# A change to a kernel

A Trainium2 kernel in raw Bass. Each change is traced through the code before it is run; then its result is given, and at the end why.

## The inputs

From the reference program:

~~~python
kernel_name = 'mk_xattn_ffn_d1_seqx_r2_db2d44'
~~~

The reference program's inputs, by name, type and shape:

~~~text
x: float32 [32, 512, 512]
ctx_1024: float32 [32, 512, 512]
L0_xattn_Wq: float32 [512, 512]
L0_xattn_bq: float32 [512]
L0_xattn_Wk: float32 [512, 512]
L0_xattn_bk: float32 [512]
L0_xattn_Wv: float32 [512, 512]
L0_xattn_bv: float32 [512]
L0_ffn_gate_weight: float32 [8, 512]
L0_ffn_ln_gamma: float32 [512]
L0_ffn_ln_beta: float32 [512]
L0_ffn_wi: float32 [8, 512, 2048]
L0_ffn_wo: float32 [8, 2048, 512]
L0_ffn_conf_w1: float32 [256, 512]
L0_ffn_conf_b1: float32 [256]
L0_ffn_conf_w2: float32 [1, 256]
L0_ffn_conf_b2: float32 [1]
L0_ffn_comp_w: float32 [1, 512]
L0_ffn_comp_b: float32 [1]
~~~

## The kernel

This version passes the check below. Parts that the changes do not touch are left out, as marked.

~~~python
import concourse.bass as bass
import numpy as np
from concourse import mybir
from contextlib import ExitStack
P = 128
BATCH, SEQ, DIM = 32, 512, 512
ROWT = SEQ // P
CB = DIM // P
EXPERTS, INNER = 8, 2048
CAPACITY = 2 * (4 * 1024) // EXPERTS
SLOTS = EXPERTS * CAPACITY
META = 8
ROW = DIM + META
# ... lines 14 to 18 left out
ISTEPS = INNER // P
# ... lines 20 to 56 left out
class Chain:
    def __init__(self, engine, sem, per):
        self.engine, self.sem, self.per = engine, sem, per
    def begin(self, round_, done=0):
        self.base, self.n = round_ * self.per, done
    def step(self, ins):
        self.n += 1
        ins.then_inc(self.sem, 1)
        return self.n
    def wait(self, n=None):
        self.engine.wait_ge(self.sem, self.base + (self.n if n is None else n))
    def end(self):
        assert self.n == self.per, (self.n, self.per)
def wait(engine, sem, value):
    if not isinstance(value, int) or value > 0:
        engine.wait_ge(sem, value)
def xattn_moe_kernel(nc, x, ctx_in, wq, wk, wv, bq, bk, bv, gate, gamma, beta, wi, wo, out):
    f32, f32r, bf16 = mybir.dt.float32, mybir.dt.float32r, mybir.dt.bfloat16
    i32, u32 = mybir.dt.int32, mybir.dt.uint32
# ... lines 76 to 86 left out
    slots = nc.dram_tensor("slots", [SLOTS, ROW], f32, kind="Internal").ap()
    outer = ExitStack()
    with outer:
        def sem(name):
            return outer.enter_context(nc.semaphore(name))
        eye = outer.enter_context(nc.sbuf_tensor("eye", [P, P], f32))
        gam, bet = (outer.enter_context(nc.sbuf_tensor(n, [P, CB], f32)) for n in ("gam", "bet"))
        w_raw = [outer.enter_context(nc.sbuf_tensor(f"w_raw{i}", [P, 2, 1024], f32)) for i in (0, 1)]
        raw_in = [sem(f"raw_in{i}") for i in (0, 1)]
        with ExitStack() as mem:
            def sb(name, shape, dt=f32):
                return mem.enter_context(nc.sbuf_tensor(name, shape, dt))
            def pb(name, shape):
                return mem.enter_context(nc.psum_tensor(name, shape, f32))
# ... lines 101 to 108 left out
            token = sb("token", [P, ROWT])
            iota8 = sb("iota8", [P, ROWT, EXPERTS])
            gate_t = sb("gate_t", [P, CB, EXPERTS])
# ... lines 112 to 117 stand in the diff
            bias16 = sb("bias16", [16, 3, 4, 8])
            running = sb("running", [P, EXPERTS])
# ... lines 120 to 126 left out
            def residual(b):
                return c_fold[:].rearrange("p a t n -> p (a t) n") if last_sequence(b) else x_res[:]
            re_buf = [sb(f"re{i}", [P, DIM]) for i in (0, 1)]
            s1, s2 = ([sb(f"{n}_{i}", [P, 2, 4, P]) for i in (0, 1)] for n in ("s1", "s2"))
            tri32, ones32 = s2[0][:, 0, 0], s2[0][:, 0, 1]
# ... lines 132 to 135 left out
            real_in = sb("real_in", [16, 3, 2, 4, 8])
            real_t = sb("real_t", [16, 2, 4, 4, 8])
# ... lines 138 to 146 stand in the diff
            st = [sb(f"st{i}", [P, ROWT]) for i in range(11)]
            q_scale, q_bias = sb("q_scale", [P, ROWT]), sb("q_bias", [P, ROWT])
            tt = [sb(f"tt{i}", [P, ROWT]) for i in range(6)]
            logit, over, e_over, cand, picked = (sb(n, [P, ROWT, EXPERTS]) for n in ("logit", "over", "e_over", "cand", "picked"))
            onehot = sb("onehot", [P, ROWT, EXPERTS], bf16)
            top = sb("top", [P, ROWT])
            first = sb("first", [P, ROWT])
            denom = sb("denom", [P, ROWT])
# ... lines 155 to 161 stand in the diff
            SETUP_DMAS = 15
# ... lines 163 to 166 left out
            setup_v = sem("setup_v")
# ... lines 168 to 170 left out
            slots_clear = sem("slots_clear")
            x_loaded, c_loaded, res_loaded = sem("x_loaded"), sem("c_loaded"), sem("res_loaded")
            last_res_loaded = sem("last_res_loaded")
            real_left, real_back = sem("real_left"), sem("real_back")
            real_loaded, real_stored = sem("real_loaded"), sem("real_stored")
            base_stored, scattered = sem("base_stored"), sem("scattered")
            sums1 = sem("sums1")
            stat1 = sem("stat1")
            q_ready = sem("q_ready")
            qf_ready, cf_ready = sem("qf_ready"), sem("cf_ready")
            f1_mm, f1_ev = sem("f1_mm"), sem("f1_ev")
            f2_mm, re_ready, conv = sem("f2_mm"), sem("re_ready"), sem("conv")
# ... lines 183 to 194 stand in the diff
            with nc.Block() as block:
                @block.sync
                def _(sp):
# ... lines 198 to 203 left out
                    def batch(b, back, ahead):
# ... lines 205 to 265 left out
                    with sp.Fori(1, BATCH - 2) as b:
                        batch(b, True, True)
                    batch(BATCH - 2, True, False)
                    batch(BATCH - 1, True, False)
                    sp.wait_ge(qf_ready, BATCH * 2)
                    sp.wait_ge(cf_ready, BATCH * 2)
                    for k in range(2):
                        load_weights(sp, w_raw, raw_in, wi, wo, 0, k)
                    store(BATCH - 1)
                    sp.wait_ge(base_stored, 16 * BATCH)
                    sp.wait_ge(scattered, 64 * BATCH)
                @block.tensor
                def _(pe):
                    pe.wait_ge(fwd_in, 16)
                    def dft(b, folded, ready, first_unit):
                        pe.wait_ge(ready, b * 2 + 2)
                        for u in range(4):
# ... lines 283 to 287 left out
                            for eo in range(2):
                                for t in range(2):
                                    last = nc.tensor.matmul(ps[:, eo * 256:eo * 256 + 256],
# ... lines 291 to 293 left out
                    def project(b, k, slots=(0, 1)):
# ... lines 295 to 303 left out
                        for s in slots:
                            for c in range(CB):
                                for n, (spec, w) in enumerate(terms):
                                    last = nc.tensor.matmul(pair[k % 2][:, s, :],
# ... lines 308 to 312 left out
                    def inverse(b, t):
                        if t == 0:
                            pe.wait_ge(ham, b * HAM + HAM_O)
                            pe.wait_ge(real_stored, b * 16 + 16)
                            wait(pe, route, b * ROUTE)
                        for tile, ps in ((0, even_ps), (1, odd_ps)):
                            if t:
                                pe.wait_ge(unfold, b * UNF + (2 if tile == 0 else 4))
                            for s in range(2):
                                last = nc.tensor.matmul(ps[:], inv[:, tile, s, t * P:(t + 1) * P],
# ... lines 323 to 337 stand in the diff
                        if t == 0:
                            pe.wait_ge(unfold, b * UNF + UNF)
                        for c in range(CB):
                            last = nc.tensor.matmul(even_ps[:, t * EXPERTS:(t + 1) * EXPERTS], x_tok_t[t % 2][:, c, :],
# ... lines 342 to 348 stand in the diff
                                last = nc.tensor.matmul(o, ones[:], onehot[:, u, :], start=(u == 0),
# ... lines 350 to 352 left out
                        last.then_inc(rank_mm, 1)
# ... lines 354 to 356 left out
                    project(0, 0)
# ... lines 358 to 408 stand in the diff
                        act.wait_ge(consts_in, 16 * SETUP_DMAS)
                        for n in range(2):
                            nc.scalar.activation(kv_raw[:, n], kv_raw[:, n], ACT.Copy, scale=memory_scale()).then_inc(scaled, 1)
# ... lines 412 to 414 left out
                    def row_sum(b, t, src, into, ready, read, sums, unused):
                        if t == 0:
                            act.wait_ge(*ready)
                            wait(act, *read)
                        if t > 1:
                            act.wait_ge(sums, b * SUMS + t - 1)
                        nc.scalar.activation(unused[t % 2][:], src[:, t, 0:DIM], ACT.Copy,
                                             accum_out=into[:, t:t + 1]).then_inc(sums, 1)
                    def square_sum(b, t, src, neg, into, mean, sums, unused):
                        if t == 0:
                            act.wait_ge(*mean)
                        act.wait_ge(sums, b * SUMS + 4 + t - 1)
                        nc.scalar.activation(unused[t % 2][:], src[:, t, 0:DIM], ACT.Square, bias=neg[:, t:t + 1],
                                             accum_out=into[:, t:t + 1]).then_inc(sums, 1)
                    def sum_x(b, t):
# ... lines 430 to 443 stand in the diff
                            nc.scalar.activation(q_rows[:, t, :], x_in[:, t, :], ACT.Identity, bias=q_bias[:, t:t + 1],
                                                 scale=q_scale[:, t:t + 1]).then_inc(q_ready, 1)
                    def spectra(b, spec, first_unit, free, between):
                        for u in range(4):
                            act.wait_ge(f1_mm, b * 8 + first_unit + u + 1)
# ... lines 449 to 456 stand in the diff
                        nc.scalar.activation(c_high[:], c_spec[:], ACT.Copy).then_inc(c_split, 1)
                    def real_parts(b, k):
                        tile, which = PROJ[k]
                        act.wait_ge(f2_mm, b * 6 + k + 1)
                        if k == 0:
                            wait(act, real_loaded, b * 16)
                        if tile == 0:
# ... lines 464 to 482 stand in the diff
                            if t < 2:
                                wait(act, logit_mm, b * 4)
                            else:
                                act.wait_ge(logit_mm, b * 4 + t - 1)
# ... lines 487 to 499 stand in the diff
                    q_of(0)
# ... lines 501 to 548 stand in the diff
                    s1c = Chain(pool, stat1, STAT1)
                    s2c = Chain(pool, stat2, STAT2)
                    rc = Chain(pool, real_step, REAL)
                    ts, tv = nc.gpsimd.tensor_scalar, nc.gpsimd.tensor_tensor
# ... lines 553 to 559 stand in the diff
                    def mean_of(c, b, sums, total, neg):
                        pool.wait_ge(sums, b * SUMS + 4)
                        c.begin(b)
                        c.step(tv(neg[:], total[:], k["minus_inv_dim"], ALU.mult))
                    def stats1(b):
                        c = s1c
                        pool.wait_ge(sums1, b * SUMS + SUMS)
# ... lines 567 to 576 left out
                        c.step(tv(e, e, k["one"], ALU.add)); c.wait()
                        c.step(tv(s, e, k["minus_one"], ALU.pow)); c.wait()
                        for _ in range(MAP_STEPS):
                            c.step(tv(u, s, k["r_map"], ALU.mult))
                            c.step(tv(v, k["one"], s, ALU.subtract)); c.wait()
                            c.step(tv(s, u, v, ALU.mult)); c.wait()
                        c.step(tv(s, s, k["strength"], ALU.mult)); c.wait()
                        c.step(tv(s, s, k["rest"], ALU.add)); c.wait()
                        c.step(tv(rs, s, pos[:], ALU.mult)); c.wait()
# ... lines 586 to 597 stand in the diff
                        c.step(tv(rstd, a, k["minus_half"], ALU.pow)); c.wait()
                        c.step(tv(r2, rstd, rstd, ALU.mult)); c.wait()
                        c.step(tv(v2, var, r2, ALU.mult)); c.wait()
                        c.step(tv(v2, v2, k["eps"], ALU.add)); c.wait()
                        c.step(tv(n2, v2, k["minus_half"], ALU.pow)); c.wait()
                        c.step(tv(a2, rstd, n2, ALU.mult))
                        c.step(tv(s1_, rstd, k["one"], ALU.add)); c.wait()
# ... lines 605 to 607 left out
                    def real_bins(b):
# ... lines 609 to 614 left out
                        for which, to in ((1, real_u), (2, real_p)):
# ... lines 616 to 632 left out
                            c.step(tv(real_v[:], real_t[:, :, 0], real_t[:, :, 1], ALU.add))
                            c.step(tv(real_t[:, :, 2], real_t[:, :, 2], real_t[:, :, 3], ALU.add)); c.wait()
                            c.step(tv(to[:], real_v[:], real_t[:, :, 2], ALU.add))
                            if which == 1:
# ... lines 637 to 662 stand in the diff
                        mean_of(s2c, b, sums2, sum2, neg2)
                    mean1(0)
                    stats1(0)
# ... lines 666 to 686 stand in the diff
                        wait(dve, f1_mm, users)
                        for eo, op in ((0, ALU.add), (1, ALU.subtract)):
                            v.tensor_tensor(dst[:, eo], src[:, 0:2], src[:, 2:4], op).then_inc(ready, 1)
# ... lines 690 to 693 left out
                    def context_low(b):
                        dve.wait_ge(c_split, b * 2 + 1)
                        v.tensor_tensor(c_low[:], c_spec[:], c_high[:].bitcast(f32), ALU.subtract).then_inc(c_split, 1)
# ... lines 697 to 709 left out
                    for n, (high, low) in enumerate(((w_kh, w_kl), (w_vh, w_vl))):
                        v.tensor_tensor(low[:], kv_raw[:, n], high[:].bitcast(f32), ALU.subtract).then_inc(w_split, 1)
                    dve.wait_ge(w_split, 2)
                    context_low(0)
# ... lines 714 to 719 stand in the diff
                        dve.wait_ge(re_ready, b * 6 + k + 1)
                        tile, which = PROJ[k]
                        dst = s1[tile] if which == 0 else s2[which - 1]
                        re = re_buf[k % 2][:].rearrange("p (h l e) -> p h l e", h=2, l=2)
                        im = pair[k % 2][:, 1, :].rearrange("p (h l e) -> p h l e", h=2, l=2)
                        a_b, d_c = dst[:, :, 0:2, :], down(dst, 3)
                        wy_re, xz_re, wy_im, xz_im = re[:, :, 0], re[:, :, 1], im[:, :, 0], im[:, :, 1]
                        v.tensor_tensor(a_b[:, 0], wy_re, xz_im, ALU.subtract).then_inc(conv, 1)
                        v.tensor_tensor(a_b[:, 1], xz_re, wy_im, ALU.add).then_inc(conv, 1)
                        v.tensor_tensor(d_c[0], wy_re, xz_im, ALU.add).then_inc(conv, 1)
                        v.tensor_tensor(d_c[1], wy_im, xz_re, ALU.subtract).then_inc(conv, 1)
# ... lines 731 to 739 left out
                    def hamilton(b, k, between=None):
                        products(b, k)
                        if between:
                            between()
                        sums(b, k)
# ... lines 745 to 762 left out
                    def back_to_parts(b, tile):
                        hc.wait()
                        r = r_spec[:, tile].rearrange("p s (h l) e -> p s h l e", h=2)
                        s = s1[tile]
                        d_c = down(s, 3)
                        both = bass.AP(d_c[0].tensor, d_c[0].offset, [list(d_c[0].ap[0]), [4 * P, 2], [-P, 2], [1, P]])
# ... lines 769 to 784 stand in the diff
                        dve.wait_ge(inv_mm, b * 4 + 2 * t + 2)
                        uc.wait(n)
                        uc.step(v.tensor_tensor(lo, lo, odd_ps[:], ALU.add))
# ... lines 788 to 810 stand in the diff
                        ro.step(v.tensor_tensor(running[:], running[:], odd_ps[:, ROWT * EXPERTS:(ROWT + 1) * EXPERTS], ALU.add))
                        ro.step(v.tensor_tensor(picked[:], cand[:], onehot[:], ALU.mult)); ro.wait()
# ... lines 813 to 867 stand in the diff
    sp.dma_start(raw[:, 0].rearrange("p (c n) -> p c n", c=CB),
                 wi[bass.ds(e, 1), :, k * 256:(k + 1) * 256].rearrange("a (c p) n -> p (a c) n", p=P)
                 ).then_inc(raw_in[k % 2], 16)
    sp.dma_start(raw[:, 1].rearrange("p (c n) -> p c n", c=2),
                 wo[bass.ds(e, 1), k * 256:(k + 1) * 256, :].rearrange("a (c p) n -> p (a c) n", p=P)
                 ).then_inc(raw_in[k % 2], 16)
def experts(nc, outer, slots, eye, gam, bet, w_raw, raw_in, wi, wo, out):
    f32, f32r, u32 = mybir.dt.float32, mybir.dt.float32r, mybir.dt.uint32
    ALU, ACT = mybir.AluOpType, mybir.ActivationFunctionType
    def sem(name):
        return outer.enter_context(nc.semaphore(name))
    with ExitStack() as mem:
        def sb(name, shape, dt=f32):
            return mem.enter_context(nc.sbuf_tensor(name, shape, dt))
        def pb(name, shape):
            return mem.enter_context(nc.psum_tensor(name, shape, f32))
# ... lines 884 to 908 left out
        with nc.Block() as block:
# ... lines 910 to 957 left out
            def _(pe):
                def turn(e, g, c):
                    n = group(e, g)
                    pe.wait_ge(normed_ready, n * GT + GT)
                    wait(pe, tv_ready, n * CB + c - 1)
                    for t in range(GT):
                        last = nc.tensor.transpose(tr_ps[c % 2][:, t * P:(t + 1) * P], normed[:, t, c * P:(c + 1) * P], eye[:])
                    last.then_inc(tr_mm, 1)
# ... lines 966 to 1038 left out
                def residual(e, g):
                    n = group(e, g)
                    wait(act, mixed_ready, n * GT)
                    for t in range(GT):
                        nc.scalar.activation(res[:, t, :], got[g][:, t, 0:DIM], ACT.Identity,
                                             bias=got[g][:, t, DIM + 5:DIM + 6],
                                             scale=got[g][:, t, DIM + 4:DIM + 5]).then_inc(res_ready, 1)
# ... lines 1046 to 1146 left out
~~~

## The check

Each version is built for the chip and then run in the instruction-level simulator with its race detector on. The run must end, and the outputs must be finite and agree with the reference within bounds. A version can fail by a data race, a semaphore race, a deadlock, NaN or inf, wrong values, a read of memory that it has not written, or a refusal by the build. The simulator fills memory that was never written with NaN and refuses most reads of bytes that still belong to an earlier tile.

## Change 1, to the kernel above

~~~diff
--- before.py
+++ after.py
@@ -112,6 +112,7 @@
             gate_b = sb("gate_b", [P, CB, EXPERTS])
             gate_g = sb("gate_g", [P, CB, EXPERTS])
             gate_c = sb("gate_c", [P, EXPERTS])
+            gate_m = sb("gate_m", [P, EXPERTS])
             values = dict(minus_half=-0.5, half=0.5, minus_one=-1.0, zero=0.0, one=1.0, eps=EPS, dim=float(DIM), seq=float(SEQ),
                           inv_dim=1.0 / DIM, minus_inv_dim=-1.0 / DIM, inv_e=float(np.exp(-1.0)), r_map=R_MAP, strength=0.1, rest=1.0 - 0.1 * 0.5)
             const = {n: sb(n, [P, ROWT]) for n in values}
@@ -138,9 +139,8 @@
             real_u = sb("real_u", [16, 2, 4, 8])
             real_v = sb("real_v", [16, 2, 4, 8])
             real_p = sb("real_p", [16, 2, 4, 8])
-            rows = sb("rows", [P, ROWT, ROW])
-            x_tok = sb("x_tok", [P, ROWT, DIM])
-            empty = x_tok[:].rearrange("p t n -> p (t n)")[:, 0:ROW].rearrange("p (o n) -> p o n", o=1)
+            rows = [sb(f"rows{i}", [P, ROWT, ROW]) for i in (0, 1)]
+            empty = rows[1][:, 0:1, :]
             x_tok_t = [sb(f"x_tok_t{i}", [P, CB, P]) for i in (0, 1)]
             sum1, sum2, square1, square2, neg1, neg2 = (sb(n, [P, ROWT]) for n in ("sum1", "sum2", "square1", "square2", "neg1", "neg2"))
             unused = [[sb(f"unused{i}{j}", [P, DIM], bf16) for j in (0, 1)] for i in (0, 1)]
@@ -155,7 +155,7 @@
             rank = sb("rank", [P, ROWT])
             far = sb("far", [P, ROWT])
             slot_f = sb("slot_f", [P, ROWT])
-            slot_i = sb("slot_i", [P, ROWT], i32)
+            slot_i = [sb(f"slot_i{i}", [P, ROWT], i32) for i in (0, 1)]
             pair = [pb(f"pair{i}", [P, 2, 512]) for i in (0, 1)]
             xt_ps = [pb(f"xt_ps{i}", [P, 512]) for i in (0, 1)]
             even_ps, odd_ps = pb("even_ps", [P, 512]), pb("odd_ps", [P, 512])
@@ -183,12 +183,14 @@
             ham = sem("ham")
             inv_mm, unfold = sem("inv_mm"), sem("unfold")
             sums2, stat2 = sem("sums2"), sem("stat2")
-            tok_ready, base_ready = sem("tok_ready"), sem("base_ready")
+            base_ready = sem("base_ready")
             g_mm, g_ev, logit_mm = sem("g_mm"), sem("g_ev"), sem("logit_mm")
             route, exp_done, rank_mm = sem("route"), sem("exp_done"), sem("rank_mm")
             real_step = sem("real_step")
-            SUMS, STAT1, STAT2, CONV, HAM, UNF, ROUTE, REAL = 8, 46, 12, 24, 54, 8, 16, 27
+            SUMS, STAT1, STAT2, CONV, HAM, UNF, ROUTE, REAL = 8, 46, 12, 24, 54, 8, 17, 27
             HAM_E, HAM_O = 27, 54
+            SETUP = 14
+            TILE_DONE = (3, 7, 4, 8)
             PROJ = [(0, 0), (0, 1), (0, 2), (1, 0), (1, 1), (1, 2)]
             def seq(v, b):
                 return v[bass.ds(b, 1), :, :].rearrange("a (t p) n -> p (a t) n", p=P)
@@ -323,15 +325,15 @@
                                                         r_spec[:, tile, s].rearrange("p c e -> p (c e)"),
                                                         start=(s == 0), stop=(s == 1))
                             last.then_inc(inv_mm, 1)
-                    def turn(b, t, f1_done):
-                        pe.wait_ge(tok_ready, b * 4 + t + 1)
+                    def turn(b, p, t, f1_done):
+                        pe.wait_ge(unfold, b * UNF + TILE_DONE[t])
                         if t < 2:
                             pe.wait_ge(f1_ev, f1_done)
                         else:
                             pe.wait_ge(g_ev, b * 4 + t - 1)
                         for c in range(CB):
                             last = nc.tensor.transpose(xt_ps[t % 2][:, c * P:(c + 1) * P],
-                                                       x_tok[:, t, c * P:(c + 1) * P], eye[:])
+                                                       rows[p][:, t, c * P:(c + 1) * P], eye[:])
                         last.then_inc(g_mm, 1)
                     def logits(b, t):
                         pe.wait_ge(g_ev, b * 4 + t + 1)
@@ -342,7 +344,7 @@
                                                     gate_g[:, c, :], start=(c == 0), stop=(c == CB - 1))
                         last.then_inc(logit_mm, 1)
                     def ranks(b):
-                        pe.wait_ge(route, b * ROUTE + 6)
+                        pe.wait_ge(route, b * ROUTE + 7)
                         for t in range(ROWT + 1):
                             o = odd_ps[:, t * EXPERTS:(t + 1) * EXPERTS]
                             for u in range(t):
@@ -358,51 +360,59 @@
                     pe.wait_ge(setup_v, 11)
                     for c in range(CB):
                         last = nc.tensor.matmul(even_ps[:, 0:EXPERTS], ones32, gate_b[:, c, :], start=(c == 0), stop=(c == CB - 1))
+                    for c in range(CB):
+                        last = nc.tensor.matmul(odd_ps[:, 0:EXPERTS], ones32, gate_g[:, c, :], start=(c == 0), stop=(c == CB - 1))
                     last.then_inc(setup_mm, 1)
                     pe.wait_ge(w_split, 2)
                     project(0, 1)
-                    pe.wait_ge(setup_v, 12)
+                    pe.wait_ge(setup_v, SETUP)
                     project(0, 2)
-                    def batch(b, back, ahead):
+                    def batch(b, p, back, ahead):
                         project(b, 3)
                         if back:
                             inverse(b - 1, 0)
                         project(b, 4)
                         if back:
                             inverse(b - 1, 1)
+                        project(b, 5)
                         if ahead:
                             dft(b + 1, c_fold, cf_ready, 0)
                             dft(b + 1, q_fold, qf_ready, 4)
-                        project(b, 5)
-                        router(b - 1, b * 8 + (16 if ahead else 8), back, ahead)
-                    def router(b, f1_done, back, ahead):
+                        router(b - 1, 1 - p, b * 8 + (16 if ahead else 8), back, ahead)
+                    def router(b, p, f1_done, back, ahead):
                         if ahead:
                             project(b + 2, 0, (0,))
                         if back:
-                            turn(b, 0, f1_done)
-                            turn(b, 1, f1_done)
+                            turn(b, p, 0, f1_done)
+                            turn(b, p, 1, f1_done)
                         if ahead:
                             project(b + 2, 0, (1,))
                         if back:
                             for t in range(2):
                                 logits(b, t)
-                                turn(b, t + 2, f1_done)
-                        if ahead:
-                            project(b + 2, 1)
+                                turn(b, p, t + 2, f1_done)
+                        if ahead:
+                            project(b + 2, 1, (0,))
                         if back:
                             logits(b, 2)
                             logits(b, 3)
                         if ahead:
+                            project(b + 2, 1, (1,))
                             project(b + 2, 2)
                         if back:
                             ranks(b)
-                    batch(0, False, True)
-                    with pe.Fori(1, BATCH - 1) as b:
-                        batch(b, True, True)
-                    batch(BATCH - 1, True, False)
+                    batch(0, 0, False, True)
+                    batch(1, 1, True, True)
+                    batch(2, 0, True, True)
+                    with pe.Fori(3, BATCH - 3, 2) as b:
+                        batch(b, 1, True, True)
+                        batch(b + 1, 0, True, True)
+                    batch(BATCH - 3, 1, True, True)
+                    batch(BATCH - 2, 0, True, True)
+                    batch(BATCH - 1, 1, True, False)
                     inverse(BATCH - 1, 0)
                     inverse(BATCH - 1, 1)
-                    router(BATCH - 1, BATCH * 8, True, False)
+                    router(BATCH - 1, 1, BATCH * 8, True, False)
                 @block.scalar
                 def _(act):
                     def scale_weights():
@@ -430,14 +440,10 @@
                         row_sum(b, t, x_in, sum1, (x_loaded, b * 16 + 16), (stat1, b * STAT1), sums1, unused[0])
                     def square_x(b, t):
                         square_sum(b, t, x_in, neg1, square1, (stat1, b * STAT1 + 1), sums1, unused[0])
-                    def sum_x2(b, t):
-                        row_sum(b, t, rows, sum2, (unfold, b * UNF + UNF), (stat2, b * STAT2), sums2, unused[1])
-                    def square_x2(b, t):
-                        square_sum(b, t, rows, neg2, square2, (stat2, b * STAT2 + 1), sums2, unused[1])
-                    def all_tiles(b, *steps):
-                        for step in steps:
-                            for t in range(ROWT):
-                                step(b, t)
+                    def sum_x2(b, p, t):
+                        row_sum(b, t, rows[p], sum2, (unfold, b * UNF + UNF), (stat2, b * STAT2), sums2, unused[1])
+                    def square_x2(b, p, t):
+                        square_sum(b, t, rows[p], neg2, square2, (stat2, b * STAT2 + 1), sums2, unused[1])
                     def q_of(b):
                         act.wait_ge(stat1, b * STAT1 + STAT1)
                         for t in range(ROWT):
@@ -449,8 +455,8 @@
                             if u == 0:
                                 wait(act, *free)
                             nc.scalar.activation(spec[:, u, :], xt_ps[u % 2][:], ACT.Copy).then_inc(f1_ev, 1)
-                            for step, b_ in between:
-                                step(b_, u)
+                            for step, *of in between:
+                                step(*of, u)
                     def context_high(b):
                         act.wait_ge(f1_ev, b * 8 + 4)
                         wait(act, f2_mm, b * 6)
@@ -464,19 +470,12 @@
                             nc.scalar.activation(real_row[0:1, which], pair[k % 2][0:1, :, :], ACT.Copy)
                         wait(act, conv, b * CONV + (k - 1) * 4)
                         nc.scalar.activation(re_buf[k % 2][:], pair[k % 2][:, 0, :], ACT.Copy).then_inc(re_ready, 1)
-                    def tokens(b):
+                    def base_of(b, p):
                         act.wait_ge(stat2, b * STAT2 + STAT2)
-                        wait(act, logit_mm, b * 4)
-                        act.wait_ge(slots_clear, 64)
                         for t in range(ROWT):
-                            nc.scalar.activation(x_tok[:, t, :], rows[:, t, 0:DIM], ACT.Identity,
-                                                 bias=rows[:, t, DIM + 3:DIM + 4],
-                                                 scale=rows[:, t, DIM + 2:DIM + 3]).then_inc(tok_ready, 1)
-                    def base_of(b):
-                        for t in range(ROWT):
-                            nc.scalar.activation(residual(b)[:, t, :], rows[:, t, 0:DIM], ACT.Identity,
-                                                 bias=rows[:, t, DIM + 5:DIM + 6],
-                                                 scale=rows[:, t, DIM + 4:DIM + 5]).then_inc(base_ready, 1)
+                            nc.scalar.activation(residual(b)[:, t, :], rows[p][:, t, 0:DIM], ACT.Identity,
+                                                 bias=rows[p][:, t, DIM + 5:DIM + 6],
+                                                 scale=rows[p][:, t, DIM + 4:DIM + 5]).then_inc(base_ready, 1)
                     def token_blocks(b, tiles):
                         for t in tiles:
                             act.wait_ge(g_mm, b * 4 + t + 1)
@@ -487,13 +486,26 @@
                             nc.scalar.activation(x_tok_t[t % 2][:].rearrange("p c e -> p (c e)"), xt_ps[t % 2][:],
                                                  ACT.Copy).then_inc(g_ev, 1)
                     def exps(b):
-                        act.wait_ge(route, b * ROUTE + 3)
+                        act.wait_ge(route, b * ROUTE + 4)
                         nc.scalar.activation(e_over[:], over[:], ACT.Exp).then_inc(exp_done, 1)
                     def spectra_c(b, *between):
                         spectra(b, c_spec, 0, (c_split, b * 2), between)
                     def spectra_q(b, *between):
                         spectra(b, q_spec, 4, (f2_mm, b * 6 - 2), between)
-                    all_tiles(0, sum_x, square_x)
+                    def sums_x(b):
+                        for t in range(ROWT):
+                            sum_x(b, t)
+                    def squares_x(b):
+                        for t in range(ROWT):
+                            square_x(b, t)
+                    def sums_x2(b, p):
+                        for t in range(ROWT):
+                            sum_x2(b, p, t)
+                    def squares_x2(b, p):
+                        for t in range(ROWT):
+                            square_x2(b, p, t)
+                    sums_x(0)
+                    squares_x(0)
                     spectra_c(0)
                     scale_weights()
                     weight_high(0, w_kh)
@@ -501,48 +513,51 @@
                     weight_high(1, w_vh)
                     context_high(0)
                     spectra_q(0)
-                    all_tiles(1, sum_x, square_x)
+                    sums_x(1)
+                    squares_x(1)
                     real_parts(0, 0)
                     real_parts(0, 1)
-                    def batch(b, back, ahead, ahead2):
-                        if ahead:
-                            q_of(b + 1)
+                    def batch(b, p, back, ahead, ahead2):
                         real_parts(b, 2)
                         real_parts(b, 3)
+                        if ahead:
+                            q_of(b + 1)
                         real_parts(b, 4)
-                        of_x2 = [[(step, b - 1)] if back else [] for step in (sum_x2, square_x2)]
-                        of_x = [[(step, b + 2)] if ahead2 else [] for step in (sum_x, square_x)]
-                        if ahead:
-                            spectra_c(b + 1, *of_x[0])
-                        if back:
-                            all_tiles(b - 1, sum_x2)
-                        if ahead:
-                            spectra_q(b + 1, *of_x2[1], *of_x[1])
+                        if back:
+                            sums_x2(b - 1, 1 - p)
+                        real_parts(b, 5)
+                        if ahead:
+                            spectra_c(b + 1, *([(square_x2, b - 1, 1 - p)] if back else []))
+                            context_high(b + 1)
+                            spectra_q(b + 1, *([(sum_x, b + 2)] if ahead2 else []))
                         else:
-                            all_tiles(b - 1, square_x2)
-                        real_parts(b, 5)
-                        if back:
-                            tokens(b - 1)
+                            squares_x2(b - 1, 1 - p)
+                        if ahead2:
+                            squares_x(b + 2)
+                        if back:
                             token_blocks(b - 1, (0, 1))
                         if ahead:
-                            context_high(b + 1)
                             real_parts(b + 1, 0)
                         if back:
                             token_blocks(b - 1, (2, 3))
-                            base_of(b - 1)
+                            base_of(b - 1, 1 - p)
                         if ahead:
                             real_parts(b + 1, 1)
                         if back:
                             exps(b - 1)
-                    batch(0, False, True, True)
-                    with act.Fori(1, BATCH - 2) as b:
-                        batch(b, True, True, True)
-                    batch(BATCH - 2, True, True, False)
-                    batch(BATCH - 1, True, False, False)
-                    all_tiles(BATCH - 1, sum_x2, square_x2)
-                    tokens(BATCH - 1)
+                    batch(0, 0, False, True, True)
+                    batch(1, 1, True, True, True)
+                    batch(2, 0, True, True, True)
+                    with act.Fori(3, BATCH - 3, 2) as b:
+                        batch(b, 1, True, True, True)
+                        batch(b + 1, 0, True, True, True)
+                    batch(BATCH - 3, 1, True, True, True)
+                    batch(BATCH - 2, 0, True, True, False)
+                    batch(BATCH - 1, 1, True, False, False)
+                    sums_x2(BATCH - 1, 1)
+                    squares_x2(BATCH - 1, 1)
                     token_blocks(BATCH - 1, range(ROWT))
-                    base_of(BATCH - 1)
+                    base_of(BATCH - 1, 1)
                     exps(BATCH - 1)
                 @block.gpsimd
                 def _(pool):
@@ -553,7 +568,7 @@
                     k = {n: t[:] for n, t in const.items()}
                     for n, v in values.items():
                         nc.gpsimd.memset(k[n], v).then_inc(zeroed, 1)
-                    for dst, v in ((ones32, 1.0), (running[:], 0.0), (rows[:], 0.0), (empty, 0.0)):
+                    for dst, v in ((ones32, 1.0), (running[:], 0.0), (rows[0][:], 0.0), (rows[1][:], 0.0)):
                         nc.gpsimd.memset(dst, v).then_inc(zeroed, 1)
                     pool.wait_ge(zeroed, ZEROED - 1)
                     pool.wait_ge(pos_in, 16)
@@ -586,12 +601,12 @@
                         c.step(tv(q_scale[:], rs, rstd, ALU.mult)); c.wait()
                         c.step(tv(q_bias[:], neg1[:], q_scale[:], ALU.mult))
                         c.end()
-                    def stats2(b):
+                    def stats2(b, p):
                         c = s2c
                         pool.wait_ge(sums2, b * SUMS + SUMS)
                         a, rstd, r2, v2, n2, var = (z[:] for z in tt)
                         neg = neg2[:]
-                        meta = rows[:, :, DIM:DIM + META]
+                        meta = rows[p][:, :, DIM:DIM + META]
                         a2, nb2, s1_, nb = (meta[:, :, k] for k in (2, 3, 4, 5))
                         c.step(tv(var, square2[:], k["inv_dim"], ALU.mult)); c.wait()
                         c.step(tv(a, var, k["eps"], ALU.add)); c.wait()
@@ -637,26 +652,25 @@
                                 c.wait()
                             left = real_u[:]
                         c.end()
-                    def scatter(b):
+                    def scatter(b, p):
                         pool.wait_ge(route, b * ROUTE + ROUTE)
                         pool.wait_ge(base_ready, b * 4 + 4)
                         tv(token[:], token[:], k["seq"], ALU.add).then_inc(token_next, 1)
                         for t in range(ROWT):
                             nc.gpsimd.indirect_dma_start(
-                                slots, bass.IndirectOffsetOnAxis(ap=slot_i[:, t:t + 1].bitcast(u32), axis=0),
-                                rows[:, t, :], None, bounds_check=SLOTS - 1, oob_is_err=False).then_inc(scattered, 16)
-                    def batch(b, product, router, ahead):
+                                slots, bass.IndirectOffsetOnAxis(ap=slot_i[p][:, t:t + 1].bitcast(u32), axis=0),
+                                rows[p][:, t, :], None, bounds_check=SLOTS - 1, oob_is_err=False).then_inc(scattered, 16)
+                    def batch(b, p, product, router, ahead):
                         if product:
                             real_bins(b - 1)
-                        if ahead:
-                            mean1(b + 1)
                         if router:
                             mean2(b - 2)
-                            stats2(b - 2)
-                        if ahead:
+                            stats2(b - 2, p)
+                        if ahead:
+                            mean1(b + 1)
                             stats1(b + 1)
                         if router:
-                            scatter(b - 2)
+                            scatter(b - 2, p)
                     def mean1(b):
                         mean_of(s1c, b, sums1, sum1, neg1)
                     def mean2(b):
@@ -666,21 +680,23 @@
                     pool.wait_ge(consts_in, 16 * SETUP_DMAS)
                     ts(bias16[:], bias16[:], float(SEQ), 0.0, ALU.mult, ALU.add).then_inc(zeroed, 1)
                     pool.wait_ge(zeroed, ZEROED)
-                    batch(0, False, False, True)
-                    batch(1, True, False, True)
+                    batch(0, 0, False, False, True)
+                    batch(1, 1, True, False, True)
                     pool.wait_ge(slots_clear, 64)
-                    with pool.Fori(2, BATCH - 1) as b:
-                        batch(b, True, True, True)
-                    batch(BATCH - 1, True, True, False)
+                    with pool.Fori(2, BATCH - 2, 2) as b:
+                        batch(b, 0, True, True, True)
+                        batch(b + 1, 1, True, True, True)
+                    batch(BATCH - 2, 0, True, True, True)
+                    batch(BATCH - 1, 1, True, True, False)
                     real_bins(BATCH - 1)
-                    for b in (BATCH - 2, BATCH - 1):
+                    for b, p in ((BATCH - 2, 0), (BATCH - 1, 1)):
                         mean2(b)
-                        stats2(b)
-                        scatter(b)
+                        stats2(b, p)
+                        scatter(b, p)
                 @block.vector
                 def _(dve):
                     v = nc.vector
-                    setup = Chain(dve, setup_v, 12)
+                    setup = Chain(dve, setup_v, SETUP)
                     hc, uc, ro = Chain(dve, ham, HAM), Chain(dve, unfold, UNF), Chain(dve, route, ROUTE)
                     def fold(b, src, dst, ready, source, users):
                         dve.wait_ge(*source)
@@ -714,6 +730,9 @@
                     folds_c(1)
                     dve.wait_ge(setup_mm, 1)
                     setup.step(v.tensor_copy(gate_c[:], even_ps[:, 0:EXPERTS]))
+                    setup.step(v.tensor_scalar(gate_m[:], odd_ps[:, 0:EXPERTS], 1.0 / DIM, None, ALU.mult))
+                    setup.wait()
+                    setup.step(v.tensor_tensor(gate_g[:], gate_g[:], bass.AP(gate_m[:].tensor, gate_m[:].offset, [list(gate_m[:].ap[0]), [0, CB], [1, EXPERTS]]), ALU.subtract))
                     setup.end()
                     setup.wait()
                     def convert(b, k):
@@ -769,16 +788,18 @@
                         hc.step(v.tensor_tensor(r[:, :, :, 0], s[:, :, 0:2, :], both, ALU.add))
                         hc.step(v.tensor_tensor(r[:, 0, :, 1], s[:, 1, 0:2, :], d_c[1], ALU.subtract))
                         hc.step(v.tensor_tensor(r[:, 1, :, 1], d_c[0], s[:, 0, 0:2, :], ALU.subtract))
-                    def add_attended(b, t):
+                    def add_attended(b, p, t):
                         if t == 0:
                             uc.begin(b)
                             if last_sequence(b):
                                 dve.wait_ge(last_res_loaded, 16)
                             else:
                                 dve.wait_ge(res_loaded, b * 16 + 16)
-                            wait(dve, scattered, b * 64)
-                            wait(dve, base_ready, b * 4)
-                        lo, hi = rows[:, t, 0:DIM], rows[:, t + 2, 0:DIM]
+                            wait(dve, scattered, (b - 1) * 64)
+                            wait(dve, base_ready, (b - 1) * 4)
+                            if p:
+                                dve.wait_ge(slots_clear, 64)
+                        lo, hi = rows[p][:, t, 0:DIM], rows[p][:, t + 2, 0:DIM]
                         dve.wait_ge(inv_mm, b * 4 + 2 * t + 1)
                         uc.step(v.tensor_tensor(lo, residual(b)[:, t, :], even_ps[:], ALU.add))
                         n = uc.step(v.tensor_tensor(hi, residual(b)[:, t + 2, :], even_ps[:], ALU.add))
@@ -788,23 +809,26 @@
                         uc.step(v.tensor_tensor(hi, hi, odd_ps[:], ALU.subtract))
                         if t == 1:
                             uc.end()
-                    def choose(b):
+                    def choose(b, p):
                         dve.wait_ge(logit_mm, b * 4 + 4)
+                        dve.wait_ge(stat2, b * STAT2 + STAT2)
                         wait(dve, rank_mm, b)
                         ro.begin(b)
                         lg = even_ps[:, 0:ROWT * EXPERTS].rearrange("p (t e) -> p t e", t=ROWT)
-                        ro.step(v.tensor_tensor(logit[:], lg, bass.AP(gate_c[:].tensor, gate_c[:].offset, [list(gate_c[:].ap[0]), [0, ROWT], [1, EXPERTS]]), ALU.add)); ro.wait()
+                        a2 = rows[p][:, :, DIM + 2:DIM + 3]
+                        ro.step(v.tensor_tensor(logit[:], lg, a2.broadcast_to([P, ROWT, EXPERTS]), ALU.mult)); ro.wait()
+                        ro.step(v.tensor_tensor(logit[:], logit[:], bass.AP(gate_c[:].tensor, gate_c[:].offset, [list(gate_c[:].ap[0]), [0, ROWT], [1, EXPERTS]]), ALU.add)); ro.wait()
                         ro.step(v.tensor_reduce(top[:], logit[:], AX.X, ALU.max)); ro.wait()
                         ro.step(v.tensor_tensor(over[:], logit[:], top[:].unsqueeze(2).broadcast_to([P, ROWT, EXPERTS]), ALU.subtract)); ro.wait()
                         ro.step(v.scalar_tensor_tensor(cand[:], over[:], 0.0, iota8[:], ALU.is_ge, ALU.mult)); ro.wait()
                         ro.step(v.tensor_reduce(first[:], cand[:], AX.X, ALU.min)); ro.wait()
                         ro.step(v.tensor_tensor(onehot[:], iota8[:], first[:].unsqueeze(2).broadcast_to([P, ROWT, EXPERTS]), ALU.is_equal))
-                    def place(b):
+                    def place(b, p):
                         dve.wait_ge(exp_done, b + 1)
                         ro.step(v.tensor_reduce(denom[:], e_over[:], AX.X, ALU.add)); ro.wait()
-                        ro.step(v.reciprocal(rows[:, :, DIM + 1], denom[:]))
+                        ro.step(v.reciprocal(rows[p][:, :, DIM + 1], denom[:]))
                         wait(dve, token_next, b)
-                        ro.step(v.tensor_scalar(rows[:, :, DIM].bitcast(i32), token[:], 1.0, None, ALU.mult))
+                        ro.step(v.tensor_scalar(rows[p][:, :, DIM].bitcast(i32), token[:], 1.0, None, ALU.mult))
                         dve.wait_ge(rank_mm, b + 1)
                         rk = odd_ps[:, 0:ROWT * EXPERTS].rearrange("p (t e) -> p t e", t=ROWT)
                         ro.step(v.tensor_tensor(cand[:], rk, bass.AP(running[:].tensor, running[:].offset, [list(running[:].ap[0]), [0, ROWT], [1, EXPERTS]]), ALU.add)); ro.wait()
@@ -813,55 +837,60 @@
                         ro.step(v.tensor_reduce(rank[:], picked[:], AX.X, ALU.add)); ro.wait()
                         ro.step(v.tensor_scalar(far[:], rank[:], float(CAPACITY), float(SKIPPED), ALU.is_ge, ALU.mult))
                         ro.step(v.scalar_tensor_tensor(slot_f[:], first[:], float(CAPACITY), rank[:], ALU.mult, ALU.add)); ro.wait()
-                        ro.step(v.scalar_tensor_tensor(slot_i[:], slot_f[:], float(CAPACITY * EXPERTS), far[:], ALU.add, ALU.add))
+                        ro.step(v.scalar_tensor_tensor(slot_i[p][:], slot_f[:], float(CAPACITY * EXPERTS), far[:], ALU.add, ALU.add))
                         ro.wait()
                         ro.end()
                     convert(0, 0)
                     convert(0, 1)
-                    def batch(b, back, ahead, ahead2):
+                    def batch(b, p, back, ahead, ahead2):
                         hc.begin(b, 12)
                         convert(b, 2)
+                        hamilton(b, 2)
+                        if back:
+                            add_attended(b - 1, 1 - p, 0)
+                        convert(b, 3)
                         if ahead:
                             folds_q(b + 1)
-                        if back:
-                            add_attended(b - 1, 0)
-                        hamilton(b, 2)
-                        convert(b, 3)
-                        if back:
-                            add_attended(b - 1, 1)
+                        convert(b, 4)
+                        if back:
+                            add_attended(b - 1, 1 - p, 1)
                         wait(dve, inv_mm, b * 4)
                         back_to_parts(b, 0)
-                        convert(b, 4)
                         hamilton(b, 4)
+                        convert(b, 5)
+                        hamilton(b, 5)
+                        back_to_parts(b, 1)
+                        hc.end()
+                        if ahead:
+                            context_low(b + 1)
                         if ahead2:
                             folds_c(b + 2)
-                        convert(b, 5)
-                        hamilton(b, 5, (lambda: context_low(b + 1)) if ahead else None)
                         if ahead:
                             convert(b + 1, 0)
-                        back_to_parts(b, 1)
-                        hc.end()
+                        if back:
+                            choose(b - 1, 1 - p)
                         if ahead:
                             convert(b + 1, 1)
-                        if back:
-                            choose(b - 1)
-                        if ahead:
-                            first_product(b + 1, (lambda: place(b - 1)) if back else None)
+                            first_product(b + 1, (lambda: place(b - 1, 1 - p)) if back else None)
                         else:
-                            place(b - 1)
+                            place(b - 1, 1 - p)
                     def first_product(b, between):
                         hc.begin(b)
                         hamilton(b, 1, between)
                     first_product(0, None)
-                    batch(0, False, True, True)
-                    with dve.Fori(1, BATCH - 2) as b:
-                        batch(b, True, True, True)
-                    batch(BATCH - 2, True, True, False)
-                    batch(BATCH - 1, True, False, False)
-                    add_attended(BATCH - 1, 0)
-                    add_attended(BATCH - 1, 1)
-                    choose(BATCH - 1)
-                    place(BATCH - 1)
+                    batch(0, 0, False, True, True)
+                    batch(1, 1, True, True, True)
+                    batch(2, 0, True, True, True)
+                    with dve.Fori(3, BATCH - 3, 2) as b:
+                        batch(b, 1, True, True, True)
+                        batch(b + 1, 0, True, True, True)
+                    batch(BATCH - 3, 1, True, True, True)
+                    batch(BATCH - 2, 0, True, True, False)
+                    batch(BATCH - 1, 1, True, False, False)
+                    add_attended(BATCH - 1, 1, 0)
+                    add_attended(BATCH - 1, 1, 1)
+                    choose(BATCH - 1, 1)
+                    place(BATCH - 1, 1)
         experts(nc, outer, slots, eye, gam, bet, w_raw, raw_in, wi, wo, out)
 def load_weights(sp, w_raw, raw_in, wi, wo, e, k):
     raw = w_raw[k % 2]
~~~

### Trace

1. The diff in order.
   - Buffers: `gate_m` is new, `rows` becomes two buffers, `x_tok` goes, `empty` becomes `rows[1][:, 0:1, :]`, and `slot_i` is doubled.
   - Semaphores: `tok_ready` goes, ROUTE goes from 16 to 17, and SETUP=14 and `TILE_DONE` are new.
   - PE: `turn` transposes raw `rows[p]`; `ranks` waits route 7; setup adds an `odd_ps` matmul; `project(b,5)` moves before the DFTs; `project(b+2,1)` is split by slot; loops step by 2.
   - ACT: `tokens` goes, `base_of` waits `stat2`, `exps` waits route 4, and the batch is reordered.
   - Pool: memsets cover both `rows`, `stats2` and `scatter` take p, and `mean1` follows `stats2`.
   - DVE: `gate_g` is centred, `choose` multiplies by a2, `add_attended` waits one batch further back, and the batch is reordered.

2. Is the arithmetic still the router's? The token was x·a2 + nb2, where `neg2` carries the negative mean. Its gate product is a2·sum((x−mean)·g) = a2·sum(x·(g−gbar)). `gate_m` is the `ones32` sum of `gate_g` over partitions and four c blocks, times 1/DIM, which is gbar. `choose` multiplies the logits by a2, then adds `gate_c`. The two forms are equal apart from fp32 rounding.

3. Setup counts. Eleven steps precede `gate_c`; then `gate_c` is 12, `gate_m` 13 and the subtract 14, which matches SETUP. `setup.wait()` stands between 13 and 14. DVE overwrites `gate_g` after `wait_ge(setup_mm, 1)`, and that increment is on the last odd matmul. The Trainium skill's TensorE page says matmuls complete in program order, so the even group is done as well. `ones32` lies in `s2[0]`, first overwritten by `convert(0,1)`, after that wait. PE waits 14 before `project(0,2)`, hence before any `logits`. VectorE reads one PSUM operand here, which is legal.

4. Route counts. `choose`: mult 1, add 2, max 3, `over` 4, `cand` 5, `first` 6, `onehot` 7. `exps` waits 4 and `ranks` waits 7. `place` keeps its ten steps, making 17. The a2 multiply has a PSUM and an SBUF input; a2 was written by Pool, and DVE waits `stat2, b*STAT2 + STAT2` first.

5. Tile completion. `add_attended` t=0 steps: lo tile 0 (1), hi tile 2 (2), lo (3), hi (4); t=1 gives tiles 1 and 3 at 7 and 8. `TILE_DONE = (3, 7, 4, 8)` is indexed by tile and agrees.

6. Loop cover and parity. PE, ACT and DVE run 0, 1, 2, then pairs (3,4) to (27,28), then 29, 30, 31. Pool runs 0, 1, pairs (2,3) to (28,29), then 30, 31, and the tail 30, 31. At b=3, p=1, back work takes batch 2 with 1−p=0. Pool's `b-2` has b's parity. The last `router(BATCH-1, 1, BATCH*8, ...)` waits 256, the whole `f1_ev` count.

7. Can DVE overwrite `rows[p]` too early? For batch B it waits `scattered, (B-1)*64`, all scatters through B−2, and `base_ready, (B-1)*4`, all base reads through B−2. PE transposes of B−2 ended before `choose(B-2)`, which waited `logit_mm`. ACT's square reads precede `base_of` through `stat2`. At B=0 and 1 the values are at most zero and are skipped. For B=2: 64 and 4. `slot_i[p]` is covered by the same scatter wait.

8. `rows[1]` as the zero source: could it be altered while the clear DMAs read it? Among the batches, only odd ones write it, first in `add_attended(1, 1, 0)`, under `if p: dve.wait_ge(slots_clear, 64)`. Pool writes its meta columns later, after its own `slots_clear` wait. The memset list still has four entries, so the `zeroed` count holds. Closed.

9. Does `scatter` see finished meta? ACT's `base_of` now waits full `stat2`, and `scatter` waits `base_ready` and all 17 route steps. `place` writes columns 0 and 1 of the meta, `stats2` 2 to 5, so their writes do not overlap.

10. Middle batch b, a deadlock search. ACT `real_parts(b,3)` needs `project(b,3)`. `q_of(b+1)` needs Pool batch b's `stats1(b+1)`, fed by ACT batch b−1. DVE `convert(b,2)`, `hamilton(b,2)`, then `add_attended(b-1,0)` need `inverse(b-1,0)`, which PE issues after `project(b,3)`. `convert(b,3)` and `folds_q(b+1)` are fed by ACT work already passed. `convert(b,4)` needs `real_parts(b,4)`, whose `project(b,4)` needs only `convert(b,2)`. Then `inverse(b-1,1)` needs unfold 2 and 4, already given, and `add_attended(b-1,1)` proceeds. ACT `sums_x2(b-1)` waits for that, and nothing before it waits for ACT's later work.

11. Later in the batch. `real_parts(b,5)` needs `project(b,5)`, freed by `convert(b,3)`. `square_x2(b-1)` needs `mean2(b-1)` from Pool batch b+1, behind `scatter(b-2)` and `real_bins(b)`. That scatter uses route and base of batch b−2, finished in batch b−1. `squares_x(b+2)` needs `mean1(b+2)`, now behind `stats2(b-1)`, whose squares ACT issues earlier, inside `spectra_c`. No cycle there.

12. The tail of the batch. `context_low(b+1)` has `context_high(b+1)` before ACT's token blocks. `convert(b+1,0)` needs `real_parts(b+1,0)`, after turns 0 and 1. `choose(b-1)` needs four logits and `stat2`; PE's interposed `project(b+1,1,(0,))` needs `convert(b,5)` and the split context, both earlier on DVE. ACT passes `base_of` and `real_parts(b+1,1)` before `exps`, and DVE runs `choose`, `convert(b+1,1)`, `place`. Consistent.

13. Does sync close a cycle? `folds_c(b+2)` now follows `context_low(b+1)`, so it depends on `square_x2(b-1)` and on `real_bins(b)`. If sync waited on that fold before moving batch b's real row, the engines would stop. The sync body's deciding lines are left out; nothing printed shows that order.

14. Moved `convert(b,4)`: it writes `s2[0]` before `back_to_parts(b,0)` and its `hc.wait()`. That function reads `s1[0]`; `hamilton(b,2)` takes its operand from `s2[1]` by `PROJ`. The bodies of `products` and `sums` are left out, so scratch use of `s2[0]` cannot be excluded. HAM order stays 12+12+3, 12+12+3.

15. PSUM reuse. `logits` into `even_ps` wait unfold 8; the next `inverse` waits complete `route`. `ranks` writes `odd_ps` after route 7. Early turns wait all `f1_ev`. The halves of `pair` are separate banks (512 fp32 = 2 KiB). `context_high(b+1)` waits `f2_mm, (b+1)*6`, and `project(b,5)` is now earlier on PE, so it is reachable. SBUF grows by under 200 bytes a partition.

16. Weighing: no printed line fails. The riskiest new access is DVE's write into a `rows[p]` used two batches before, closed by `wait(dve, scattered, (b - 1) * 64)` and its `base_ready` partner. The remaining doubt is the unseen sync order in step 13, then step 14. The forecast is a pass.

Verdict before the run: it passes the check (chance of passing: 72 in 100).

### Result

The version failed with a semaphore race.

~~~text
SemaphoreRace: DVE (I-5087) waits for semaphore $122 scattered >= 64, which can be met by Pool (I-3872) (incremented it to 16), Pool (I-3875) (incremented it to 32), Pool (I-3878) (incremented it to 48), Pool (I-3881) (incremented it to 64) and also by Pool (I-4163) (incremented it to 80), Pool (I-4166) (incremented it to 96), Pool (I-4169) (incremented it to 112), Pool (I-4172) (incremented it to 128): on hardware the wait may pass after either.
~~~

## Trying a fix

DVE's wait for `scattered` at 64 is `wait(dve, scattered, (b - 1) * 64)` in `add_attended` at b=2, p=0. It is meant to cover `scatter(0)`, whose four DMAs bring the count to 16 through 64. The increments to 80 through 128 are `scatter(1)`'s. The changed wait lags one batch, so DVE no longer holds `scatter(1)` back, and its DMAs may be in flight beside those of `scatter(0)`. DMA completions are not ordered, so 64 may include increments of batch 1 while `rows[0]` is still being read. Step 7 took the total for proof of the oldest batch. A repair needs a count per buffer: `scatter(b)` increments `scattered[p]`, and only (b - p) / 2 earlier batches, 64 each, precede it. The final sync wait must take both counts. Returning to `b * 64` would undo the overlap.

~~~diff
--- before.py
+++ after.py
@@ -174,5 +174,6 @@
             real_left, real_back = sem("real_left"), sem("real_back")
             real_loaded, real_stored = sem("real_loaded"), sem("real_stored")
-            base_stored, scattered = sem("base_stored"), sem("scattered")
+            base_stored = sem("base_stored")
+            scattered = [sem(f"scattered{i}") for i in (0, 1)]
             sums1 = sem("sums1")
             stat1 = sem("stat1")
@@ -276,5 +277,6 @@
                     store(BATCH - 1)
                     sp.wait_ge(base_stored, 16 * BATCH)
-                    sp.wait_ge(scattered, 64 * BATCH)
+                    for i in (0, 1):
+                        sp.wait_ge(scattered[i], 32 * BATCH)
                 @block.tensor
                 def _(pe):
@@ -660,5 +662,5 @@
                             nc.gpsimd.indirect_dma_start(
                                 slots, bass.IndirectOffsetOnAxis(ap=slot_i[p][:, t:t + 1].bitcast(u32), axis=0),
-                                rows[p][:, t, :], None, bounds_check=SLOTS - 1, oob_is_err=False).then_inc(scattered, 16)
+                                rows[p][:, t, :], None, bounds_check=SLOTS - 1, oob_is_err=False).then_inc(scattered[p], 16)
                     def batch(b, p, product, router, ahead):
                         if product:
@@ -796,5 +798,5 @@
                             else:
                                 dve.wait_ge(res_loaded, b * 16 + 16)
-                            wait(dve, scattered, (b - 1) * 64)
+                            wait(dve, scattered[p], (b - p) * 32)
                             wait(dve, base_ready, (b - 1) * 4)
                             if p:
~~~

With one semaphore per buffer, `scatter(b)` follows DVE's wait for batch b through `route`, so no uncounted increment can meet that wait. The values are 0 for batches 0 and 1, 64 for 2 and 3, and 1024 per parity at the end. One semaphore is added where `tok_ready` was removed. A use of `scattered` in left-out lines would break, and the failure may have hidden a fault in the unseen sync order. A pass is still likelier. Chance of passing: 77 in 100.

The patched version passed the check.

The run confirms the split count: the patched version passed in the simulator, and it was not run on a chip. The patch cures the fault, gives up no part of the change and keeps the overlap of the two buffers' scatters, for one more semaphore. The pass also shows that the forecast's worry about `scattered` in left-out lines did not come true. No other printed place needs mending.

## Why change 1 failed

The rule is in the Trainium skill's DMA page: up to 16 engines each post their own +1, so when DMAs in flight share one semaphore, a later DMA's increments can fill an earlier one's count. On hardware the wait may then pass early (not run).

In the original kernel `b * 64` let DVE write batch b's `rows` only after every earlier scatter had landed. Batch b's own scatters follow that write through `route`, so the wait counted every increment that could come before it.

The trace in hindsight. Step 7 went wrong. It read `scattered, (B-1)*64` as "all scatters through B−2", which assumes that a count identifies the DMAs that made it. Its closing sentence, that `slot_i[p]` is covered by the same scatter wait, fails for the same reason.

The question to ask was which uncounted increments could arrive before the wait without being ordered after the counted ones. `add_attended(b - 1, 1 - p, 0)` follows the previous batch's `place`, and the waits printed in `scatter` are only for `route` and `base_ready`.

Step 16 chose this very wait as the closing line of the riskiest access, so the right place was visited and closed falsely.

The `base_ready` partner in step 7 does hold: those increments come from ACT, which the Trainium skill gives as strict FIFO. The doubts left in steps 13 and 14 did not show as failures in the run of the patched version.

To carry over. When a buffer is doubled and a wait on a DMA semaphore drops to an older count, check what orders the newer DMAs' increments. They are safe when they are ordered after the wait, or after the increments that the wait counts. If they are ordered after neither, the count does not prove that the older ones landed. A semaphore per buffer keeps the overlap; waiting for the newer DMAs as well, or holding them back until the older ones have landed, is also correct but gives that overlap up.
